# A change to a kernel

A Trainium2 kernel in raw Bass. Each change is traced through the code before it is run; then its result is given, and at the end why.

## The inputs

From the reference program:

~~~python
kernel_name = 'mk_flamingo_gated_d2_seqx_r8_2fed6c'
~~~

The reference program's inputs, by name, type and shape:

~~~text
x: float32 [8, 128, 256]
ctx_2048: float32 [8, 128, 256]
g_xattn: float32 [2]
g_ffn: float32 [2]
L0_xattn_ssm_kernel: float32 [16, 256]
L0_xattn_D: float32 [16]
L0_ffn_w_gate: float32 [256, 8]
L0_ffn_w_gate_up: float32 [8, 256, 256]
L0_ffn_w_down: float32 [8, 128, 256]
L0_ffn_w_sh_gate_up: float32 [256, 1024]
L0_ffn_w_sh_down: float32 [512, 256]
L1_ffn_w_router: float32 [256, 32]
L1_ffn_corr_bias: float32 [32]
L1_ffn_gate_w: float32 [32, 256, 176]
L1_ffn_up_w: float32 [32, 256, 176]
L1_ffn_down_w: float32 [32, 176, 256]
L1_ffn_sh_gate_w: float32 [256, 352]
L1_ffn_sh_up_w: float32 [256, 352]
L1_ffn_sh_down_w: float32 [352, 256]
~~~

## The kernel

This version passes the check below. Parts that the changes do not touch are left out, as marked.

~~~python
from contextlib import ExitStack
import numpy as np
import concourse.bass as bass
from concourse import mybir
from concourse.alu_op_type import AluOpType as ALU
F32 = mybir.dt.float32
F32R = mybir.dt.float32r
BF16 = mybir.dt.bfloat16
U32 = mybir.dt.uint32
ACT = mybir.ActivationFunctionType
AX = mybir.AxisListType
P = 128
B, S, D = 8, 128, 256
T = B * S
KT = D // P
HALF = 512
NHALF = T // HALF
HB = HALF // S
A_HEADS, A_HD = 16, 8
C_HEADS, C_HD = 16, 16
TH = P // C_HD
HQ = 4
NQ = C_HEADS // HQ
TOEP = 4
EPS = 1e-5
RSQRT_MAGIC = 0x5F3759DF
MASK = -10000.0 * C_HD ** 0.5
LOWEST = -3.0e38
EXPERTS = [8, 32]
TOPK = [2, 6]
GROUPS, GSIZE, TOPG = 8, 4, 4
HID = [128, 176]
SHARED = [4, 3]
ROUTED = [E * M // P for E, M in zip(EXPERTS, HID)]
NT = [s + r for s, r in zip(SHARED, ROUTED)]
CHUNK = 16
GU = 2 * KT * P
WCOLS = GU + D
def build(nc, a, out):
    with ExitStack() as ctx:
        def sb(name, shape, dt=F32):
            return ctx.enter_context(nc.sbuf_tensor(name, shape, dt))
        def sem(name):
            return ctx.enter_context(nc.semaphore(name))
        X = sb("X", [P, B, D])
        xh = sb("xh", [P, B, D])
        xT_hi = sb("xT_hi", [P, KT, T], F32R)
        xT_lo = sb("xT_lo", [P, KT, T], F32R)
# ... lines 49 to 58 left out
        V = sb("V", [P, B, C_HEADS, C_HD + 1])
        KBD = sb("KBD", [P, B, KT, TH, S])
        cmask = sb("cmask", [P, HQ, S], BF16)
        lag_rows = sb("lag_rows", [A_HEADS, P + D])
        skip = sb("skip", [A_HEADS, 1])
        w_raw = sb("w_raw", [P, 2, WCOLS])
        bias1 = sb("bias1", [P, EXPERTS[1]])
        wr = [sb(f"wr{n}", [P, KT, EXPERTS[n]]) for n in range(2)]
        h_hi = [sb(f"h_hi{k}", [P, T], F32R) for k in range(2)]
        h_lo = [sb(f"h_lo{k}", [P, T], F32R) for k in range(2)]
        w_hi = [sb(f"w_hi{k}", [P, WCOLS], F32R) for k in range(2)]
        w_lo = [sb(f"w_lo{k}", [P, WCOLS], F32R) for k in range(2)]
        ARENA = 15 * 1024
        arena = sb("arena", [P, ARENA])
        at = [0]
        def take(*shape):
            n = int(np.prod(shape))
            v = arena[:, at[0]:at[0] + n]
            at[0] += n
            assert at[0] <= ARENA, at[0]
            if len(shape) == 1:
                return v
            names = "abcd"[:len(shape)]
            return v.rearrange(f"p ({' '.join(names)}) -> p {' '.join(names)}", **dict(zip(names, shape)))
# ... lines 83 to 92 left out
        combT = take(T)
# ... lines 94 to 115 left out
        psum = ctx.enter_context(nc.psum_tensor("psum", [P, 8, HALF], F32))
        bank = [psum[:, k, :] for k in range(8)]
        in_x = [sem(f"in_x{h}") for h in range(NHALF)]
        in_kT, in_V, in_gates, in_small, in_kbd = (sem(n) for n in
            ("in_kT", "in_V", "in_gates", "in_small", "in_kbd"))
        in_lags, lags_ready, lags_out = sem("in_lags"), sem("lags_ready"), sem("lags_out")
        in_toep = [sem(f"in_toep{k}") for k in range(TOEP)]
        pool_const, pool_kbd0, pool_v1 = sem("pool_const"), sem("pool_kbd0"), sem("pool_v1")
        dve_step = sem("dve_step")
        act_gates = sem("act_gates")
        norm_ready = sem("norm_ready")
        xt_ready = sem("xt_ready")
        xt_out = sem("xt_out")
        xlo_ready = sem("xlo_ready")
        kv_ready, conv_done, prod_ready, conv_out = (sem(n) for n in
            ("kv_ready", "conv_done", "prod_ready", "conv_out"))
        oT_ready = sem("oT_ready")
        x_new = sem("x_new")
        names = ("logits", "logits_kept", "router_in", "router_act", "comb_ready", "comb_T", "comb_copied",
                 "comb_out", "whi_gu", "whi_d", "first_lo", "wlo_gu", "wlo_d", "gu_done", "down_done", "silu_done",
                 "sc_done", "h_done", "hhi_done", "hlo_done", "y_bank", "y_copied", "yT_ready", "x_full")
        L = [{name: sem(f"{name}{n}") for name in names} for n in range(2)]
        w_in = [[sem(f"w_in{n}_{k}") for k in range(2)] for n in range(2)]
        c_in = [[sem(f"c_in{n}_{k}") for k in range(2)] for n in range(2)]
        (xr_ready, q_T, q_out, s_ready, mx_ready, sm_ready, exp_done, pt_ready, pt_out, pv_ready, o_out) = (
            sem(n) for n in ("xr_ready", "q_T", "q_out", "s_ready", "mx_ready", "sm_ready", "exp_done",
                             "pt_ready", "pt_out", "pv_ready", "o_out"))
        c_stats = sem("c_stats")
        out_done = sem("out_done")
        comb_dram = [nc.dram_tensor("comb_rows0", (EXPERTS[0], T), F32, kind="Internal").ap(),
                     nc.dram_tensor("comb_rows1", (ROUTED[1] * P // CHUNK, T), F32, kind="Internal").ap()]
        lag_dram = nc.dram_tensor("lag_rows_dram", (A_HEADS, P + D), F32, kind="Internal").ap()
        def over(ap, *shape):
            return ap.unsqueeze(len(ap.shape)).broadcast_to([*ap.shape, shape[0]])
        XBANK = [[[5, 6], [7, 4]], [[2, 3], [5, 6]]]
        LOGITS = [5, 4]
        routed_pairs = [ROUTED[n] // 2 for n in range(2)]
        def turn(t, h):
            return 2 * h + t + 1 if isinstance(t, int) and t < 2 else 2 * t + (h + 1)
        def turn_before(t, h):
            return turn(t - 1, h) if isinstance(t, int) else 2 * t + (h - 1)
        block = ctx.enter_context(nc.Block())
        @block.sync
        def _(sp):
            sp.dma_start(lag_rows[:, P:], a["lags"]).then_inc(in_lags, 16)
            sp.dma_start(skip[:], a["skip"].unsqueeze(1)).then_inc(in_lags, 16)
            sp.dma_start(kT, a["ctx_T_rev"]).then_inc(in_kT, 16)
            sp.wait_ge(lags_ready, 2)
            sp.dma_start(lag_dram, lag_rows[:]).then_inc(lags_out, 16)
            sp.wait_ge(lags_out, 16)
            toeplitz = bass.AP(lag_dram.tensor, lag_dram.offset + 1, [[1, P], [P + D, A_HEADS], [1, D]])
            def load_toep(h, k):
                sp.dma_start(toep[k], toeplitz[:, bass.ds(h, 1), :].rearrange("p o l -> p (o l)")).then_inc(in_toep[k], 16)
            for k in range(TOEP):
                load_toep(k, k)
            with sp.Fori(1, A_HEADS // TOEP) as i:
                for k in range(TOEP):
                    sp.wait_ge(conv_done, TOEP * i + (k + 1 - TOEP))
                    load_toep(TOEP * i + k, k)
            sp.wait_ge(pool_kbd0, 1)
            for h in range(TH):
                rows = slice(h * C_HD, (h + 1) * C_HD)
                for t in range(KT):
                    sp.dma_start(KBD[rows, :, t, h, :], a["ctx_T"][t, rows]).then_inc(in_kbd, 16)
            def expert_loads(n):
                q, R = L[n], ROUTED[n]
                def weights(t, k):
                    if isinstance(t, int) and t < 2:
                        sp.wait_ge(q["first_lo"], 2 * t + 2)
                    else:
                        sp.wait_ge(q["wlo_d"], t - 1)
                    sp.dma_start(w_raw[:, k, :], a[f"w{n}"][t + 2]).then_inc(w_in[n][k], 16)
                def combine(r, k):
                    if n == 0:
                        src = comb_dram[0][r].unsqueeze(0).broadcast_to([P, T])
                        sp.dma_start(cb[k], src).then_inc(c_in[n][k], 16)
                    else:
                        c = P // CHUNK
                        src = comb_dram[1][bass.ds(r * c, c), :].unsqueeze(1).broadcast_to([c, CHUNK, T])
                        sp.dma_start(cb[k], src).then_inc(c_in[n][k], 16)
                for t in range(2):
                    weights(t, t)
                sp.wait_ge(q["comb_copied"], 2)
                if n == 0:
                    sp.dma_start(comb_dram[0], combT[0:EXPERTS[0], :]).then_inc(q["comb_out"], 16)
                else:
                    rep = HID[1] // CHUNK
                    sp.dma_start(comb_dram[1].rearrange("(e c) t -> e c t", c=rep),
                                 combT[0:EXPERTS[1], :].unsqueeze(1).broadcast_to([EXPERTS[1], rep, T])
                                 ).then_inc(q["comb_out"], 16)
                weights(2, 0)
                sp.wait_ge(q["comb_out"], 16)
                for k in range(2):
                    combine(k, k)
                for t in range(3, SHARED[n]):
                    weights(t, t % 2)
                with sp.Fori(0, routed_pairs[n] - 1) as i:
                    for k in range(2):
                        t = 2 * i + (SHARED[n] + k)
                        weights(t, (SHARED[n] + k) % 2)
                        sp.wait_ge(q["sc_done"], 4 * i + 2 * (k + 1))
                        combine(2 * i + (k + 2), k)
            expert_loads(0)
            sp.wait_ge(L[0]["wlo_d"], NT[0] - 2)
            for k in range(2):
                sp.dma_start(w_raw[:, k, :], a["w1"][k]).then_inc(w_in[1][k], 16)
            expert_loads(1)
            for q in range(B // 2):
                sp.wait_ge(x_new, 8 + q + 1)
                sp.dma_start(out[2 * q:2 * q + 2].rearrange("b s d -> s b d"), X[:, 2 * q:2 * q + 2, :]).then_inc(out_done, 16)
            sp.wait_ge(out_done, 16 * (B // 2))
        @block.gpsimd
        def _(pool):
            def diagonal(m, n):
                pool.memset(m[:], 0.0).then_inc(pool_const, 1)
                pool.wait_ge(pool_const, n)
                pool.affine_select(out=m[:], in_=m[:], compare_op=ALU.not_equal, fill=1.0,
                                   base=0, pattern=[[-1, P]], channel_multiplier=1).then_inc(pool_const, 1)
            diagonal(ident, 1)
            kT3 = kT.rearrange("p t b s -> p (t b) s")
            def key_value(h, k, first):
                if not first:
                    pool.wait_ge(conv_done, h - 1)
                src = kT3[:, :, bass.ds(h * A_HD, A_HD)]
                pool.tensor_tensor(kv[k], src.unsqueeze(3).broadcast_to([P, KT * B, A_HD, A_HD]),
                                   src.unsqueeze(2).broadcast_to([P, KT * B, A_HD, A_HD]), ALU.mult).then_inc(kv_ready, 1)
            pool.wait_ge(in_kT, 16)
            for k in range(2):
                key_value(k, k, True)
            with pool.Fori(1, A_HEADS // 2) as i:
                for k in range(2):
                    key_value(2 * i + k, k, False)
            diagonal(ident_bf, 3)
            pool.memset(cmask[:], 0.0).then_inc(pool_const, 1)
            pool.wait_ge(pool_const, 5)
            pool.affine_select(out=cmask[:], in_=cmask[:], compare_op=ALU.is_ge, fill=MASK,
                               base=0, pattern=[[0, HQ], [-1, S]], channel_multiplier=1).then_inc(pool_const, 1)
            pool.memset(KBD[:], 0.0).then_inc(pool_kbd0, 1)
            pool.wait_ge(in_V, 16)
            pool.memset(V[:, :, :, C_HD:], 1.0).then_inc(pool_v1, 1)
            for q in L:
                for t in range(2):
                    for cols, high in ((slice(0, GU), q["whi_gu"]), (slice(GU, WCOLS), q["whi_d"])):
                        pool.wait_ge(high, t + 1)
                        pool.tensor_tensor(w_lo[t][:, cols], w_raw[:, t, cols], w_hi[t][:, cols].bitcast(F32),
                                           ALU.subtract).then_inc(q["first_lo"], 1)
        @block.scalar
        def _(act):
            for h in range(NHALF):
                act.dma_start(X[:, h * HB:(h + 1) * HB, :],
                              a["x"][h * HB:(h + 1) * HB].rearrange("b s d -> s b d")).then_inc(in_x[h], 16)
            act.dma_start(gates[:], a["gates"].unsqueeze(0).broadcast_to([P, 4])).then_inc(in_gates, 16)
            act.wait_ge(in_toep[1], 16)
            for k in range(2):
                act.dma_start(w_raw[:, k, :], a["w0"][k]).then_inc(w_in[0][k], 16)
            for n in range(2):
                act.dma_start(wr[n][:], a[f"wr{n}"]).then_inc(in_small, 16)
            act.dma_start(bias1[:], a["bias1"].unsqueeze(0).broadcast_to([P, EXPERTS[1]])).then_inc(in_small, 16)
            act.dma_start(V[:], a["ctx_v"]).then_inc(in_V, 16)
            act.wait_ge(in_gates, 16)
# ... lines 276 to 279 left out
            def first_high(n):
                for t in range(2):
                    act.wait_ge(w_in[n][t], 16)
                    act.copy(w_hi[t][:, :GU], w_raw[:, t, :GU]).then_inc(L[n]["whi_gu"], 1)
                    act.copy(w_hi[t][:, GU:], w_raw[:, t, GU:]).then_inc(L[n]["whi_d"], 1)
            def experts(n, transposed):
                q, S0, N = L[n], SHARED[n], NT[n]
                def split_gu(t, k, landed=None):
                    act.wait_ge(w_in[n][k], 16 * (t // 2 + 1) if landed is None else landed)
                    act.wait_ge(q["gu_done"], turn(0, 1) if isinstance(t, int) and t == 2 else 2 * t - 2)
                    act.copy(w_hi[k][:, :GU], w_raw[:, k, :GU]).then_inc(q["whi_gu"], 1)
                def silu(t, h):
                    act.wait_ge(q["gu_done"], turn(t, h))
                    act.activation(sg[:, h * HALF:(h + 1) * HALF], bank[2 * h], ACT.Silu).then_inc(q["silu_done"], 1)
                def high(t, k, h):
                    cols = slice(h * HALF, (h + 1) * HALF)
                    act.wait_ge(q["h_done"], turn(t, h))
                    act.copy(h_hi[k][:, cols], hh[:, cols]).then_inc(q["hhi_done"], 1)
                def step(t, k, landed=None, last=False):
                    if not last:
                        split_gu(t + 1, 1 - k, landed)
                    act.wait_ge(q["down_done"], t - 1)
                    act.copy(w_hi[k][:, GU:], w_raw[:, k, GU:]).then_inc(q["whi_d"], 1)
                    for h in range(NHALF):
                        silu(t, h)
                    for h in range(NHALF):
                        high(t, k, h)
                def x_high(h):
                    for t in range(KT):
                        act.wait_ge(xt_ready, 4 * transposed + KT * h + t + 1)
                        act.copy(xT_hi[:, t, h * HALF:(h + 1) * HALF], bank[XBANK[n][h][t]]).then_inc(xt_out, 1)
                def x_whole(h):
                    for t in range(KT):
                        act.wait_ge(xlo_ready, 4 * (transposed - 1) + KT * h + t + 1)
                        act.copy(xT[:, t, h * HALF:(h + 1) * HALF], bank[XBANK[n][h][t]]).then_inc(q["x_full"], 1)
                x_high(0)
                x_whole(0)
                silu(0, 0)
                high(0, 0, 0)
                silu(1, 0)
                x_high(1)
                x_whole(1)
                high(1, 1, 0)
                silu(0, 1)
                high(0, 0, 1)
                E = EXPERTS[n]
                if n == 0:
                    act.wait_ge(q["router_in"], 1)
                    act.activation(rt[1][:, :, 0:E], rt[0][:, :, 0:E], ACT.Exp).then_inc(q["router_act"], 1)
                else:
                    act.wait_ge(q["logits"], 1)
                    act.activation(rt[1][:, :, 0:E], bank[LOGITS[n]][:, 0:B * E].rearrange("p (b e) -> p b e", b=B),
                                   ACT.Sigmoid).then_inc(q["logits_kept"], 1)
                silu(1, 1)
                high(1, 1, 1)
                split_gu(2, 0)
                step(2, 0)
                for h in range(NHALF):
                    act.wait_ge(q["comb_T"], h + 1)
                    act.copy(combT[0:E, h * HALF:(h + 1) * HALF], bank[h][0:E, :]).then_inc(q["comb_copied"], 1)
                for t in range(3, S0):
                    step(t, t % 2)
                with act.Fori(0, routed_pairs[n] - 1) as i:
                    for k in range(2):
                        step(2 * i + (S0 + k), (S0 + k) % 2, 16 * i + 16 * ((S0 + k + 1) // 2 + 1))
                step(N - 2, N % 2)
                step(N - 1, (N - 1) % 2, last=True)
                for h in range(NHALF):
                    for t in range(KT):
                        act.wait_ge(q["y_bank"], KT * h + t + 1)
# ... lines 350 to 352 left out
            def queries(b, k):
                act.wait_ge(q_T, b + 1)
                act.copy(qc[k], bank[6][:, 0:D].rearrange("p (t s) -> p t s", t=KT)).then_inc(q_out, 1)
            def exponentials(b, k, j):
                act.wait_ge(sm_ready, NQ * b + (j + 1))
                act.activation(Pm[k][j], Sm[j % 2], ACT.Exp, scale=C_HD ** -0.5).then_inc(exp_done, 1)
            def attend(b, k, last=False, ahead=True):
                for j in range(NQ):
                    act.wait_ge(pt_ready, NQ * b + (j + 1))
                    act.copy(PTs[j % 2], bank[4 + j % 2].rearrange("p (h s) -> p h s", h=HQ)).then_inc(pt_out, 1)
                    if not last:
                        exponentials(b + 1, 1 - k, j)
                    if j == 1 and ahead:
                        queries(b + 2, k)
            for b in range(2):
# ... lines 368 to 380 left out
        def _(dve):
            class Chain:
                def __init__(self):
                    self.n = 0
                def add(self, ins):
                    ins.then_inc(dve_step, 1)
                    self.n += 1
                def wait(self):
                    dve.wait_ge(dve_step, self.n)
                def link(self, ins):
                    self.add(ins)
                    self.wait()
# ... lines 393 to 395 left out
            STEPS = 13
            def statistics_step(h, m):
# ... lines 398 to 414 left out
                else:
                    chain.add(dve.scalar_tensor_tensor(out=y, in0=t, scalar=1.5, in1=y, op0=ALU.add, op1=ALU.mult))
            def statistics(h, first=0, last=STEPS):
                for m in range(first, last):
                    statistics_step(h, m)
            def batch_statistics(b):
                chain.add(dve.bn_stats(bnst[:, b, :], X[:, b, :]))
            def norm_rows(b0, b1):
                chain.wait()
                for b in range(b0, b1):
                    dve.tensor_scalar(xh[:, b, :], X[:, b, :], mv[:, b, 0:1], rstd[:, b:b + 1],
                                      ALU.subtract, ALU.mult).then_inc(norm_ready, 1)
            q3 = qT.rearrange("p t (b s) -> p (t b) s", b=B)
            def weigh(h, k, first=False):
                dve.wait_ge(conv_done, h + 1)
                if not first:
                    dve.wait_ge(conv_out, h - 1)
                y = psum[:, 4 + 2 * k:6 + 2 * k, :].rearrange("p t (b j i) -> p (t b) j i", b=B, j=A_HD)
                q = q3[:, :, bass.ds(h * A_HD, A_HD)].unsqueeze(2).broadcast_to([P, KT * B, A_HD, A_HD])
                dve.tensor_tensor(prod[k], y, q, ALU.mult).then_inc(prod_ready, 1)
            def reduce(h, k):
                dve.wait_ge(prod_ready, h + 1)
                dve.tensor_reduce(oA[:, :, bass.ds(h * A_HD, A_HD)], prod[k], AX.X, ALU.add).then_inc(conv_out, 1)
# ... lines 438 to 456 left out
            def add_pair(q, ready, gate, before):
                dve.wait_ge(ready, q + 1)
                rows = X[:, 2 * q:2 * q + 2, :].rearrange("p b d -> p (b d)")
                dve.scalar_tensor_tensor(out=rows, in0=bank[q], scalar=tgates[:, gate:gate + 1], in1=rows,
                                         op0=ALU.mult, op1=ALU.add).then_inc(x_new, 1)
                if before < 8:
                    dve.wait_ge(x_new, before + q + 1)
                    for b in (2 * q, 2 * q + 1):
                        batch_statistics(b)
# ... lines 466 to 487 left out
            def softmax_in(q, E):
                logits = bank[LOGITS[0]][:, 0:B * E].rearrange("p (b e) -> p b e", b=B)
                dve.wait_ge(q["logits"], 1)
                link(dve.tensor_reduce(rs[0], logits, AX.X, ALU.max))
                dve.tensor_tensor(rt[0][:, :, 0:E], logits, over(rs[0], E), ALU.subtract).then_inc(q["router_in"], 1)
            def route0(q):
                E, K = EXPERTS[0], TOPK[0]
                e, p, sel, c = (rt[k][:, :, 0:E] for k in (1, 2, 3, 4))
                dve.wait_ge(q["router_act"], 1)
                link(dve.tensor_reduce(rs[0], e, AX.X, ALU.add))
                link(dve.reciprocal(rs[1], rs[0]))
                link(dve.tensor_tensor(p, e, over(rs[1], E), ALU.mult))
                top_mask(p, E, K, sel)
                link(dve.tensor_tensor(c, p, sel, ALU.mult))
                link(dve.tensor_reduce(rs[0], c, AX.X, ALU.add))
                link(dve.reciprocal(rs[1], rs[0]))
                dve.tensor_tensor(comb[:, :, 0:E], c, over(rs[1], E), ALU.mult).then_inc(q["comb_ready"], 1)
            def groups1(q):
                E = EXPERTS[1]
                score, sfc = rt[1], rt[2]
                dve.wait_ge(q["logits_kept"], 1)
                link(dve.tensor_tensor(sfc, score, bias1[:].unsqueeze(1).broadcast_to([P, B, E]), ALU.add))
                pair = sfc.rearrange("p b (x y) -> p (b x) y", y=2)
                hi2, lo2 = (rt[k].rearrange("p b e -> p (b e)")[:, 0:B * GROUPS * 2] for k in (4, 5))
                chain.add(dve.tensor_tensor(hi2, pair[:, :, 0], pair[:, :, 1], ALU.max))
                chain.add(dve.tensor_tensor(lo2, pair[:, :, 0], pair[:, :, 1], ALU.min))
                chain.wait()
                hi2, lo2 = (v.rearrange("p (g y) -> p g y", y=2) for v in (hi2, lo2))
                t1, t2, t3 = (rt[k].rearrange("p b e -> p (b e)")[:, B * GROUPS * 2:B * GROUPS * 3] for k in (4, 5, 6))
                gs = rt[6].rearrange("p b e -> p (b e)")[:, 0:B * GROUPS]
                chain.add(dve.tensor_tensor(t1, hi2[:, :, 0], hi2[:, :, 1], ALU.max))
                chain.add(dve.tensor_tensor(t2, hi2[:, :, 0], hi2[:, :, 1], ALU.min))
                chain.add(dve.tensor_tensor(t3, lo2[:, :, 0], lo2[:, :, 1], ALU.max))
                chain.wait()
                link(dve.tensor_tensor(t2, t2, t3, ALU.max))
                link(dve.tensor_tensor(gs, t1, t2, ALU.add))
                top_mask(gs.rearrange("p (b g) -> p b g", b=B), GROUPS, TOPG, gmask)
                fill = rt[4].rearrange("p b e -> p (b e)")[:, 0:B * GROUPS]
                gm = gmask.rearrange("p b g -> p (b g)")
                link(dve.tensor_scalar(fill, gm, 1.0, -LOWEST, ALU.subtract, ALU.mult))
                s4 = sfc.rearrange("p b (g e) -> p (b g) e", e=GSIZE)
                link(dve.tensor_tensor(s4, s4, over(gm, GSIZE), ALU.mult))
                link(dve.tensor_tensor(s4, s4, over(fill, GSIZE), ALU.add))
            def route1(q):
                score, sfc, sel = rt[1], rt[2], rt[3]
                top_mask(sfc, EXPERTS[1], TOPK[1], sel)
                dve.tensor_tensor(comb, score, sel, ALU.mult).then_inc(q["comb_ready"], 1)
            def low(n, transposed, h):
                for t in range(KT):
                    cols = slice(h * HALF, (h + 1) * HALF)
                    dve.wait_ge(xt_out, 4 * transposed + KT * h + t + 1)
                    dve.tensor_tensor(xT_lo[:, t, cols], bank[XBANK[n][h][t]], xT_hi[:, t, cols].bitcast(F32),
                                      ALU.subtract).then_inc(xlo_ready, 1)
            def hidden(n, t, h, r=None):
                q, cols = L[n], slice(h * HALF, (h + 1) * HALF)
                dve.wait_ge(q["silu_done"], turn(t, h))
                if not isinstance(t, int) or t > 0:
                    dve.wait_ge(q["hlo_done"], turn_before(t, h))
                if r is None:
                    dve.tensor_tensor(hh[:, cols], sg[:, cols], bank[2 * h + 1], ALU.mult).then_inc(q["h_done"], 1)
                else:
                    index, slot, landed = r
                    if h == 0:
                        dve.wait_ge(c_in[n][slot], landed)
                    dve.tensor_tensor(hh[:, cols], sg[:, cols], cb[slot][:, cols], ALU.mult).then_inc(q["sc_done"], 1)
                    dve.wait_ge(q["sc_done"], 2 * index + (h + 1))
                    dve.tensor_tensor(hh[:, cols], hh[:, cols], bank[2 * h + 1], ALU.mult).then_inc(q["h_done"], 1)
            def hidden_low(n, t, k, h):
                q, cols = L[n], slice(h * HALF, (h + 1) * HALF)
                dve.wait_ge(q["hhi_done"], turn(t, h))
                dve.tensor_tensor(h_lo[k][:, cols], hh[:, cols], h_hi[k][:, cols].bitcast(F32),
                                  ALU.subtract).then_inc(q["hlo_done"], 1)
            def experts(n, transposed):
                q, S0, N = L[n], SHARED[n], NT[n]
                def split_gu(t, k):
                    dve.wait_ge(q["whi_gu"], t + 1)
                    dve.tensor_tensor(w_lo[k][:, :GU], w_raw[:, k, :GU], w_hi[k][:, :GU].bitcast(F32),
                                      ALU.subtract).then_inc(q["wlo_gu"], 1)
                def step(t, k, r=None, last=False):
                    if not last:
                        split_gu(t + 1, 1 - k)
                    dve.wait_ge(q["whi_d"], t + 1)
                    dve.tensor_tensor(w_lo[k][:, GU:], w_raw[:, k, GU:], w_hi[k][:, GU:].bitcast(F32),
                                      ALU.subtract).then_inc(q["wlo_d"], 1)
                    for h in range(NHALF):
                        hidden(n, t, h, r)
                    for h in range(NHALF):
                        hidden_low(n, t, k, h)
                hidden_low(n, 0, 0, 0)
                low(n, transposed, 1)
                hidden(n, 1, 0)
                hidden_low(n, 1, 1, 0)
                hidden(n, 0, 1)
                hidden_low(n, 0, 0, 1)
                if n == 0:
                    softmax_in(q, EXPERTS[0])
                else:
                    groups1(q)
                hidden(n, 1, 1)
                hidden_low(n, 1, 1, 1)
                split_gu(2, 0)
                (route0 if n == 0 else route1)(q)
                for t in range(2, S0):
                    step(t, t % 2)
                with dve.Fori(0, routed_pairs[n] - 1) as i:
                    for k in range(2):
                        step(2 * i + (S0 + k), (S0 + k) % 2, (2 * i + k, k, 16 * i + 16))
                for k in range(2):
                    step(N - 2 + k, (N + k) % 2, (ROUTED[n] - 2 + k, k, 16 * routed_pairs[n]), last=k == 1)
            def clear_counts():
                for c in counts[:, 0, :, 0:16], counts[:, 1, :, 0:16]:
                    chain.add(dve.memset(c, 0.0))
            clear_counts()
# ... lines 601 to 612 left out
            def normed(b, k):
                dve.tensor_scalar(xr[k], X[:, bass.ds(b, 1), :].rearrange("p o d -> p (o d)"), mv[:, bass.ds(b, 1), 0:1].rearrange("p o c -> p (o c)"), rstd[:, bass.ds(b, 1)],
                                  ALU.subtract, ALU.mult).then_inc(xr_ready, 1)
            def less_maximum(b, j, first=False):
                scores = bank[j].rearrange("p (h s) -> p h s", h=HQ)
                dve.wait_ge(s_ready, NQ * b + (j + 1))
                dve.tensor_reduce(mx[j % 2], scores, AX.X, ALU.max).then_inc(mx_ready, 1)
                dve.wait_ge(mx_ready, NQ * b + (j + 1))
                if not (first and j < 2):
                    dve.wait_ge(exp_done, NQ * b + (j - 1))
                dve.tensor_tensor(Sm[j % 2], scores, over(mx[j % 2], S), ALU.subtract).then_inc(sm_ready, 1)
            def add_heads(b):
                o = bank[7][:, 0:C_HEADS * (C_HD + 1)].rearrange("p (h c) -> p h c", h=C_HEADS)
                dve.wait_ge(pv_ready, b + 1)
                dve.reciprocal(rC[0], o[:, :, C_HD]).then_inc(o_out, 1)
                dve.wait_ge(o_out, 4 * b + 1)
                dve.tensor_scalar(rC[1], rC[0], tgates[:, 1:2], None, ALU.mult).then_inc(o_out, 1)
                dve.wait_ge(o_out, 4 * b + 2)
                dve.tensor_tensor(oC, o[:, :, 0:C_HD], over(rC[1], C_HD), ALU.mult).then_inc(o_out, 1)
                dve.wait_ge(o_out, 4 * b + 3)
                xb = X[:, bass.ds(b, 1), :].rearrange("p o d -> p (o d)")
                dve.tensor_tensor(xb, xb, oC.rearrange("p h c -> p (h c)"), ALU.add).then_inc(o_out, 1)
                dve.wait_ge(o_out, 4 * b + 4)
                dve.bn_stats(bnst[:, bass.ds(b, 1), :].rearrange("p o c -> p (o c)"), xb).then_inc(c_stats, 1)
# ... lines 637 to 643 left out
            for q in range(2):
                add_pair(2 + q, y0, 2, 4)
                for j in (2 * q, 2 * q + 1):
                    less_maximum(0, j, first=True)
            def attend(b, k, first=False, last=False, ahead=True, half=None, steps=()):
                if ahead:
                    dve.wait_ge(q_out, b + 1)
                    normed(b + 2, k)
                for j in range(NQ):
                    if not last:
                        less_maximum(b + 1, j)
                    if j == 0 and not first:
                        add_heads(b - 1)
                    for m in steps[j * len(steps) // NQ:(j + 1) * len(steps) // NQ]:
                        statistics_step(half, m)
            attend(0, 0, first=True, half=1, steps=range(STEPS))
            chain.wait()
            with dve.Fori(0, 2) as i:
                for k in range(2):
                    attend(2 * i + (1 + k), (1 + k) % 2)
            dve.wait_ge(c_stats, HB)
            attend(5, 1, half=0, steps=range(7))
            attend(6, 0, ahead=False, half=0, steps=range(7, STEPS))
            norm_rows(0, HB)
            clear_counts()
            attend(7, 1, last=True, ahead=False)
            low(1, 2, 0)
            add_heads(7)
            dve.wait_ge(c_stats, B)
            statistics(1, 0, 5)
            hidden(1, 0, 0)
            statistics(1, 5)
            norm_rows(HB, B)
            experts(1, 2)
            for q in range(B // 2):
                add_pair(q, L[1]["yT_ready"], 3, 8)
        @block.tensor
        def _(pe):
            def transpose_norm(n, h, banks):
                for t in range(KT):
                    for b in range(h * HB, (h + 1) * HB):
                        pe.wait_ge(norm_ready, B * n + b + 1)
                        c = (b - h * HB) * S
                        mm = pe.transpose(bank[banks[t]][:, c:c + S], xh[:, b, t * P:(t + 1) * P], ident[:])
                    mm.then_inc(xt_ready, 1)
            def convolve(h, slot, landed, first=False):
                k = slot % 2
                pe.wait_ge(kv_ready, h + 1)
                pe.wait_ge(in_toep[slot], landed)
                if not first:
                    pe.wait_ge(prod_ready, h - 1)
                near, far = toep[slot][:, 0:P], toep[slot][:, P:D]
                kv0, kv1 = (kv[k][:, t * B:(t + 1) * B].rearrange("p b j i -> p (b j i)") for t in range(KT))
                pe.matmul(bank[4 + 2 * k], near, kv0, start=True, stop=True)
                pe.matmul(bank[5 + 2 * k], far, kv0, start=True, stop=False)
                pe.matmul(bank[5 + 2 * k], near, kv1, start=False, stop=True).then_inc(conv_done, 1)
            convolve(0, 0, 16, first=True)
            pe.wait_ge(pool_const, 2)
            for h in range(NHALF):
                transpose_norm(0, h, [h, 2 + h])
            convolve(1, 1, 16, first=True)
            for k in range(2, TOEP):
                convolve(k, k, 16)
# ... lines 707 to 716 left out
            def experts(n, norm, transposed):
                q, S0, N, E = L[n], SHARED[n], NT[n], EXPERTS[n]
                def gate_up_half(t, k, h):
                    x = slice(h * HALF, (h + 1) * HALF)
                    for g in range(2):
                        m = 0
                        for c in range(KT):
                            w = slice((g * KT + c) * P, (g * KT + c + 1) * P)
                            for wp, xp in ((w_hi[k], xT_hi), (w_hi[k], xT_lo), (w_lo[k], xT_hi)):
                                mm = pe.matmul(bank[2 * h + g], wp[:, w], xp[:, c, x], start=m == 0, stop=m == 3 * KT - 1)
                                m += 1
                    mm.then_inc(q["gu_done"], 1)
                def left(t, h):
                    pe.wait_ge(q["silu_done"], turn_before(t, h))
                    pe.wait_ge(q["h_done"], turn_before(t, h))
                def gate_up(t, k):
                    pe.wait_ge(q["wlo_gu"], t - 1)
                    for h in range(NHALF):
                        left(t, h)
                        gate_up_half(t, k, h)
                def down_half(t, k, h, first=False, last=False):
                    pe.wait_ge(q["hlo_done"], turn(t, h))
                    x = slice(h * HALF, (h + 1) * HALF)
                    for c in range(KT):
                        w = slice(GU + c * P, GU + (c + 1) * P)
                        for m, (wp, hp) in enumerate(((w_hi[k], h_hi[k]), (w_hi[k], h_lo[k]), (w_lo[k], h_hi[k]))):
                            mm = pe.matmul(bank[4 + 2 * c + h], wp[:, w], hp[:, x], start=first and m == 0,
                                           stop=last and m == 2, skip_group_check=True)
                        if last:
                            mm.then_inc(q["y_bank"], 1)
                    return mm
                def down(t, k, first=False):
                    if isinstance(t, int) and t < 2:
                        pe.wait_ge(q["first_lo"], 2 * t + 2)
                    else:
                        pe.wait_ge(q["wlo_d"], t - 1)
                    for h in range(NHALF):
                        mm = down_half(t, k, h, first)
                    mm.then_inc(q["down_done"], 1)
                def logits(h):
                    pe.wait_ge(q["x_full"], KT * (h + 1))
                    for b in range(h * HB, (h + 1) * HB):
                        for c in range(KT):
                            mm = pe.matmul(bank[LOGITS[n]][:, b * E:(b + 1) * E], xT[:, c, b * S:(b + 1) * S], wr[n][:, c, :],
                                           start=c == 0, stop=c == KT - 1)
                    return mm
                pe.wait_ge(q["first_lo"], 1)
                pe.wait_ge(xlo_ready, 4 * (transposed - 1) + KT)
                gate_up_half(0, 0, 0)
                pe.wait_ge(in_small, 48)
                logits(0)
                pe.wait_ge(q["first_lo"], 3)
                left(1, 0)
                gate_up_half(1, 1, 0)
                transpose_norm(norm, 1, XBANK[n][1])
                pe.wait_ge(xlo_ready, 4 * transposed)
                gate_up_half(0, 0, 1)
                logits(1).then_inc(q["logits"], 1)
                left(1, 1)
                gate_up_half(1, 1, 1)
                pe.wait_ge(q["router_in" if n == 0 else "logits_kept"], 1)
                down(0, 0, first=True)
                gate_up(2, 0)
                down(1, 1)
                pe.wait_ge(q["comb_ready"], 1)
                pe.wait_ge(q["silu_done"], 5)
                pe.wait_ge(q["h_done"], 5)
                for h in range(NHALF):
                    for b in range(h * HB, (h + 1) * HB):
                        c = (b - h * HB) * S
                        mm = pe.transpose(bank[h][0:E, c:c + S], comb[:, b, 0:E], ident[:])
                    mm.then_inc(q["comb_T"], 1)
                pe.wait_ge(q["comb_copied"], 2)
                for t in range(3, S0):
                    gate_up(t, t % 2)
                    down(t - 1, (t - 1) % 2)
                with pe.Fori(0, routed_pairs[n] - 1) as i:
                    for k in range(2):
                        gate_up(2 * i + (S0 + k), (S0 + k) % 2)
                        down(2 * i + (S0 + k - 1), (S0 + k - 1) % 2)
                def to_rows(h):
                    pe.wait_ge(q["y_copied"], KT * (h + 1))
                    for p in range(h * HB // 2, (h + 1) * HB // 2):
                        for b in (2 * p, 2 * p + 1):
                            for t in range(KT):
                                c = (b % 2) * D + t * P
                                mm = pe.transpose(bank[p][:, c:c + P], yT[:, t, b * S:(b + 1) * S], ident[:])
                        mm.then_inc(q["yT_ready"], 1)
                gate_up(N - 2, N % 2)
                down(N - 3, (N - 3) % 2)
                gate_up(N - 1, (N - 1) % 2)
                pe.wait_ge(q["wlo_d"], N - 2)
                for h in range(NHALF):
                    down_half(N - 2, N % 2, h)
                    if h == 1:
                        to_rows(0)
                    down_half(N - 1, (N - 1) % 2, h, last=True)
                to_rows(1)
            transpose_norm(1, 0, XBANK[0][0])
            experts(0, 1, 1)
            def queries(b, k):
                pe.wait_ge(xr_ready, b + 1)
                if not isinstance(b, int) or b > 0:
                    pe.wait_ge(q_out, b)
                for t in range(KT):
                    mm = pe.transpose(bank[6][:, t * S:(t + 1) * S], xr[k][:, t * P:(t + 1) * P], ident[:])
                mm.then_inc(q_T, 1)
            def scores(b, k, j, first=False):
                if j == 0:
                    pe.wait_ge(q_out, b + 1)
                if first:
                    pe.wait_ge(x_new, 4 + j + 1)
                else:
                    pe.wait_ge(sm_ready, NQ * b + (j + 1 - NQ))
                t, h = j // (NQ // KT), HQ * (j % (NQ // KT))
                pe.matmul(bank[j], ident_bf[:], cmask[:].rearrange("p h s -> p (h s)"), start=True, stop=False)
                pe.matmul(bank[j], qc[k][:, t, :], KBD[:, bass.ds(b, 1), t, h:h + HQ, :].rearrange("p o h s -> p (o h s)"),
                          start=False, stop=True).then_inc(s_ready, 1)
            def values(b, j, wait_out=True):
                pe.wait_ge(pt_out, NQ * b + (j + 1))
                if j == 0 and wait_out:
                    pe.wait_ge(o_out, 4 * b - 1)
                for h in range(HQ):
                    head = HQ * j + h
                    c = head * (C_HD + 1)
                    mm = pe.matmul(bank[7][:, c:c + C_HD + 1], PTs[j % 2][:, h, :],
                                   V[:, bass.ds(b, 1), head, :].rearrange("p o c -> p (o c)"), start=True, stop=True)
                if j == NQ - 1:
                    mm.then_inc(pv_ready, 1)
            def attend(b, k, first=False, last=False, ahead=True):
                for j in range(NQ):
                    if not last:
                        scores(b + 1, 1 - k, j)
                    pe.wait_ge(exp_done, NQ * b + (j + 1))
                    if not (first and j < 2):
                        pe.wait_ge(pt_out, NQ * b + (j - 1))
                    for h in range(HQ):
                        mm = pe.transpose(bank[4 + j % 2][:, h * S:(h + 1) * S], Pm[k][j][:, h, :], ident[:])
                    mm.then_inc(pt_ready, 1)
                    if j == 1 and ahead:
                        queries(b + 2, k)
                    if j > 0:
                        values(b, j - 1, wait_out=not first)
                    elif not first:
                        values(b - 1, NQ - 1)
                    if last and j == 2:
                        transpose_norm(2, 0, XBANK[1][0])
# ... lines 864 to 878 left out
            experts(1, 2, 2)
def _pack(gate, up, down):
    n = gate.shape[1] // P
    g, u = (w.reshape(KT, P, n, P).transpose(2, 1, 0, 3).reshape(n, P, KT * P) for w in (gate, up))
    return np.concatenate([g, u, down.reshape(n, P, D)], axis=2)
def _flat(w):
    return w.transpose(1, 0, 2).reshape(D, -1)
# ... lines 886 to 910 left out
def kernel(**inputs):
# ... lines 912 to 915 left out
    for name, v in _lay_out({k: np.asarray(v) for k, v in inputs.items()}).items():
        v = np.ascontiguousarray(v)
        arrays[f"in_{name}_dram"] = v
        args[name] = nc.dram_tensor(f"in_{name}_dram", v.shape, mybir.dt.from_np(v.dtype), kind="ExternalInput").ap()
    out = nc.dram_tensor("out_0_dram", (B, S, D), F32, kind="ExternalOutput").ap()
# ... lines 921 to 924 left out
~~~

## The check

Each version is built for the chip and then run in the instruction-level simulator with its race detector on. The run must end, and the outputs must be finite and agree with the reference within bounds. A version can fail by a data race, a semaphore race, a deadlock, NaN or inf, wrong values, a read of memory that it has not written, or a refusal by the build. The simulator fills memory that was never written with NaN and refuses most reads of bytes that still belong to an earlier tile. The race detector takes semaphore waits and drains, with what follows from them, as order. Queue order serves between TensorE's matmuls and transposes, except in the row-tile case below; on another engine it does not order a compute instruction's write after an earlier compute instruction's read, whatever the distance. It also counts as data races, when nothing orders them, two engines on one PSUM bank and 32-partition quadrant, reads included; two matmuls from different row tiles of one tiling mode into one bank and quadrant; and two Pool instructions in which different Q7 cores both read or both write the same 16 partitions, the cores being counted from each operand's start partition. A wait on an engine's compute instruction covers its earlier compute instructions. Most reads of SBUF or PSUM bytes last written under another tensor's name are refused, padding included.

## Change 1, to the kernel above

~~~diff
--- before.py
+++ after.py
@@ -33,6 +33,7 @@
 SHARED = [4, 3]
 ROUTED = [E * M // P for E, M in zip(EXPERTS, HID)]
 NT = [s + r for s, r in zip(SHARED, ROUTED)]
+FIRST = 3
 CHUNK = 16
 GU = 2 * KT * P
 WCOLS = GU + D
@@ -141,6 +142,7 @@
             sem(n) for n in ("xr_ready", "q_T", "q_out", "s_ready", "mx_ready", "sm_ready", "exp_done",
                              "pt_ready", "pt_out", "pv_ready", "o_out"))
         c_stats = sem("c_stats")
+        comb_rest = sem("comb_rest")
         out_done = sem("out_done")
         comb_dram = [nc.dram_tensor("comb_rows0", (EXPERTS[0], T), F32, kind="Internal").ap(),
                      nc.dram_tensor("comb_rows1", (ROUTED[1] * P // CHUNK, T), F32, kind="Internal").ap()]
@@ -180,10 +182,10 @@
             def expert_loads(n):
                 q, R = L[n], ROUTED[n]
                 def weights(t, k):
-                    if isinstance(t, int) and t < 2:
+                    if isinstance(t, int) and t < FIRST:
                         sp.wait_ge(q["first_lo"], 2 * t + 2)
                     else:
-                        sp.wait_ge(q["wlo_d"], t - 1)
+                        sp.wait_ge(q["wlo_d"], t + (1 - FIRST))
                     sp.dma_start(w_raw[:, k, :], a[f"w{n}"][t + 2]).then_inc(w_in[n][k], 16)
                 def combine(r, k):
                     if n == 0:
@@ -200,13 +202,17 @@
                     sp.dma_start(comb_dram[0], combT[0:EXPERTS[0], :]).then_inc(q["comb_out"], 16)
                 else:
                     rep = HID[1] // CHUNK
-                    sp.dma_start(comb_dram[1].rearrange("(e c) t -> e c t", c=rep),
-                                 combT[0:EXPERTS[1], :].unsqueeze(1).broadcast_to([EXPERTS[1], rep, T])
-                                 ).then_inc(q["comb_out"], 16)
+                    def store(e0, e1, done):
+                        sp.dma_start(comb_dram[1][e0 * rep:e1 * rep].rearrange("(e c) t -> e c t", c=rep),
+                                     combT[e0:e1, :].unsqueeze(1).broadcast_to([e1 - e0, rep, T])).then_inc(done, 16)
+                    store(0, 2, q["comb_out"])
                 weights(2, 0)
                 sp.wait_ge(q["comb_out"], 16)
                 for k in range(2):
                     combine(k, k)
+                if n == 1:
+                    store(2, EXPERTS[1], comb_rest)
+                    sp.wait_ge(comb_rest, 16)
                 for t in range(3, SHARED[n]):
                     weights(t, t % 2)
                 with sp.Fori(0, routed_pairs[n] - 1) as i:
@@ -216,7 +222,7 @@
                         sp.wait_ge(q["sc_done"], 4 * i + 2 * (k + 1))
                         combine(2 * i + (k + 2), k)
             expert_loads(0)
-            sp.wait_ge(L[0]["wlo_d"], NT[0] - 2)
+            sp.wait_ge(L[0]["wlo_d"], NT[0] - FIRST)
             for k in range(2):
                 sp.dma_start(w_raw[:, k, :], a["w1"][k]).then_inc(w_in[1][k], 16)
             expert_loads(1)
@@ -245,20 +251,25 @@
             with pool.Fori(1, A_HEADS // 2) as i:
                 for k in range(2):
                     key_value(2 * i + k, k, False)
+            def first_low(n, tiles):
+                q = L[n]
+                for t in tiles:
+                    k = t % 2
+                    for cols, high in ((slice(0, GU), q["whi_gu"]), (slice(GU, WCOLS), q["whi_d"])):
+                        pool.wait_ge(high, t + 1)
+                        pool.tensor_tensor(w_lo[k][:, cols], w_raw[:, k, cols], w_hi[k][:, cols].bitcast(F32),
+                                           ALU.subtract).then_inc(q["first_lo"], 1)
             diagonal(ident_bf, 3)
             pool.memset(cmask[:], 0.0).then_inc(pool_const, 1)
             pool.wait_ge(pool_const, 5)
             pool.affine_select(out=cmask[:], in_=cmask[:], compare_op=ALU.is_ge, fill=MASK,
                                base=0, pattern=[[0, HQ], [-1, S]], channel_multiplier=1).then_inc(pool_const, 1)
-            pool.memset(KBD[:], 0.0).then_inc(pool_kbd0, 1)
             pool.wait_ge(in_V, 16)
             pool.memset(V[:, :, :, C_HD:], 1.0).then_inc(pool_v1, 1)
-            for q in L:
-                for t in range(2):
-                    for cols, high in ((slice(0, GU), q["whi_gu"]), (slice(GU, WCOLS), q["whi_d"])):
-                        pool.wait_ge(high, t + 1)
-                        pool.tensor_tensor(w_lo[t][:, cols], w_raw[:, t, cols], w_hi[t][:, cols].bitcast(F32),
-                                           ALU.subtract).then_inc(q["first_lo"], 1)
+            first_low(0, range(2))
+            pool.memset(KBD[:], 0.0).then_inc(pool_kbd0, 1)
+            first_low(0, range(2, FIRST))
+            first_low(1, range(FIRST))
         @block.scalar
         def _(act):
             for h in range(NHALF):
@@ -322,6 +333,7 @@
                 high(1, 1, 0)
                 silu(0, 1)
                 high(0, 0, 1)
+                split_gu(2, 0)
                 E = EXPERTS[n]
                 if n == 0:
                     act.wait_ge(q["router_in"], 1)
@@ -332,7 +344,6 @@
                                    ACT.Sigmoid).then_inc(q["logits_kept"], 1)
                 silu(1, 1)
                 high(1, 1, 1)
-                split_gu(2, 0)
                 step(2, 0)
                 for h in range(NHALF):
                     act.wait_ge(q["comb_T"], h + 1)
@@ -566,9 +577,10 @@
                 def step(t, k, r=None, last=False):
                     if not last:
                         split_gu(t + 1, 1 - k)
-                    dve.wait_ge(q["whi_d"], t + 1)
-                    dve.tensor_tensor(w_lo[k][:, GU:], w_raw[:, k, GU:], w_hi[k][:, GU:].bitcast(F32),
-                                      ALU.subtract).then_inc(q["wlo_d"], 1)
+                    if not isinstance(t, int) or t >= FIRST:
+                        dve.wait_ge(q["whi_d"], t + 1)
+                        dve.tensor_tensor(w_lo[k][:, GU:], w_raw[:, k, GU:], w_hi[k][:, GU:].bitcast(F32),
+                                          ALU.subtract).then_inc(q["wlo_d"], 1)
                     for h in range(NHALF):
                         hidden(n, t, h, r)
                     for h in range(NHALF):
@@ -585,7 +597,6 @@
                     groups1(q)
                 hidden(n, 1, 1)
                 hidden_low(n, 1, 1, 1)
-                split_gu(2, 0)
                 (route0 if n == 0 else route1)(q)
                 for t in range(2, S0):
                     step(t, t % 2)
@@ -664,9 +675,9 @@
             dve.wait_ge(c_stats, HB)
             attend(5, 1, half=0, steps=range(7))
             attend(6, 0, ahead=False, half=0, steps=range(7, STEPS))
+            attend(7, 1, last=True, ahead=False)
             norm_rows(0, HB)
             clear_counts()
-            attend(7, 1, last=True, ahead=False)
             low(1, 2, 0)
             add_heads(7)
             dve.wait_ge(c_stats, B)
@@ -730,7 +741,7 @@
                     pe.wait_ge(q["silu_done"], turn_before(t, h))
                     pe.wait_ge(q["h_done"], turn_before(t, h))
                 def gate_up(t, k):
-                    pe.wait_ge(q["wlo_gu"], t - 1)
+                    pe.wait_ge(q["wlo_gu"], t + (1 - FIRST))
                     for h in range(NHALF):
                         left(t, h)
                         gate_up_half(t, k, h)
@@ -746,10 +757,10 @@
                             mm.then_inc(q["y_bank"], 1)
                     return mm
                 def down(t, k, first=False):
-                    if isinstance(t, int) and t < 2:
+                    if isinstance(t, int) and t < FIRST:
                         pe.wait_ge(q["first_lo"], 2 * t + 2)
                     else:
-                        pe.wait_ge(q["wlo_d"], t - 1)
+                        pe.wait_ge(q["wlo_d"], t + (1 - FIRST))
                     for h in range(NHALF):
                         mm = down_half(t, k, h, first)
                     mm.then_inc(q["down_done"], 1)
@@ -776,8 +787,10 @@
                 gate_up_half(1, 1, 1)
                 pe.wait_ge(q["router_in" if n == 0 else "logits_kept"], 1)
                 down(0, 0, first=True)
-                gate_up(2, 0)
-                down(1, 1)
+                pe.wait_ge(q["first_lo"], 5)
+                for h in range(NHALF):
+                    left(2, h)
+                    gate_up_half(2, 0, h)
                 pe.wait_ge(q["comb_ready"], 1)
                 pe.wait_ge(q["silu_done"], 5)
                 pe.wait_ge(q["h_done"], 5)
@@ -786,6 +799,7 @@
                         c = (b - h * HB) * S
                         mm = pe.transpose(bank[h][0:E, c:c + S], comb[:, b, 0:E], ident[:])
                     mm.then_inc(q["comb_T"], 1)
+                down(1, 1)
                 pe.wait_ge(q["comb_copied"], 2)
                 for t in range(3, S0):
                     gate_up(t, t % 2)
@@ -805,7 +819,7 @@
                 gate_up(N - 2, N % 2)
                 down(N - 3, (N - 3) % 2)
                 gate_up(N - 1, (N - 1) % 2)
-                pe.wait_ge(q["wlo_d"], N - 2)
+                pe.wait_ge(q["wlo_d"], N - 1 + (1 - FIRST))
                 for h in range(NHALF):
                     down_half(N - 2, N % 2, h)
                     if h == 1:
~~~

### Trace

1. Hunks in order.
   - `FIRST = 3` is added, along with the semaphore `comb_rest`.
   - SP `weights`: the `first_lo` form covers t < 3, and later tiles wait for `wlo_d` at t - 2.
   - SP layer 1: the `comb_dram[1]` write is cut into `store(0, 2)` and `store(2, 32)`.
   - The SP wait before layer 1's loads becomes NT[0] - 3.
   - Pool: `first_low` covers tiles 0, 1 and 2, and the KBD memset moves behind layer 0's first two tiles.
   - ACT: `split_gu(2, 0)` moves before the router activation.
   - DVE: `split_gu(2, 0)` is gone, `step(2)` skips its down split, and `norm_rows`/`clear_counts` move behind `attend(7)`.
   - PE: `wlo_gu` and `wlo_d` thresholds fall by one, tile 2's gate/up waits `first_lo` 5, and `down(1, 1)` moves behind the comb transposes.

2. Counts. Pool increments `first_lo` twice a tile, so tile 2 gives 5 (gate/up) and 6 (down). DVE's first `wlo_gu` and `wlo_d` are now for tile 3. NT = [4 + 8, 3 + 44] = [12, 47]. Tile t ≥ 3 needs count t - 2, and the totals are 9 and 44. The tail wait `N - 1 + (1 - FIRST)` is N - 3, which is 9 or 44, and the layer change waits for 9. These agree.

3. Does Pool overwrite `w_lo[0]` for tile 2 too soon? The gate/up part waits `whi_gu` 3. ACT gives that after `gu_done` ≥ turn(0, 1) = 3, which is the end of `gate_up_half(0, 0, 1)`. The down part waits `whi_d` 3, given in `step(2, 0)` after `act.wait_ge(q["down_done"], t - 1)`, which is 1. Both slots are free by then. Pool operands are SBUF only. Next, `weights(2, 0)` waits `first_lo` 6 before replacing the raw tile, so Pool's read is covered.

4. Can the KBD order form a cycle? Pool's first two tiles wait for ACT's `first_high(0)`, whose weights ACT itself loads. The call to `first_high(0)` lies in left-out lines. After it comes `pool_kbd0`, then SP's KBD loads, then `weights(0, 0)`, then ACT's `split_gu(2, 0)` at `w_in` 32. Pool needs `whi_gu` 3 only after the memset. No printed wait closes a cycle.

5. Does ACT's earlier `split_gu(2, 0)` block the router? It waits for `gu_done` 3 and tile 2's landing. PE issues `gate_up_half(0, 0, 1)` before `logits(1)` with no wait on router work, and SP needs only `first_lo` 2. Progress holds in both layers.

6. PE's transposes before `down(1, 1)`: they need `comb_ready`, `silu_done` 5 and `h_done` 5. ACT reaches silu(2, 0) with `gu_done` 4 and `down_done` 1, both given earlier. DVE's routing does not wait for down(1). Bank 0 and 1 readers of tile 2's first half are finished at counts 5. ACT's step(3) needs `down_done` 2, and PE issues down(1) before waiting for `comb_copied`. This holds.

7. Layer 0 downs. S0 = 4, so `for t in range(3, S0)` calls `down(2, 0)` with a Python integer: 2 < FIRST, hence `first_lo` ≥ 6. The Fori then begins at down(3), which needs `wlo_d` 1. Correct.

8. Layer 1 downs. S0 = 3, so `range(3, 3)` is empty. The Fori calls `down(2 * i + (S0 + k - 1), ...)`. At i = 0, k = 0 that is tile 2, but t is a loop expression. The test `isinstance(t, int) and t < FIRST` is false, and PE waits `wlo_d` ≥ 2 + (1 - 3) = 0, which is always met. Before the change that wait was for 1, on DVE's split of tile 2. Now the writer of tile 2's `w_lo[0][:, GU:]` is Pool, with `first_lo` 6.

9. Does another wait carry Pool's sixth increment to PE? Before this down:
   - PE directly waits `first_lo` 5, which covers only the gate/up instruction.
   - `gate_up(3)` waits `wlo_gu` 1. DVE gives it after `whi_gu` 4, which ACT gives after `w_in[1][1]` 32, and SP issued that load after `first_lo` 4.
   - `left(3, h)` needs silu/h counts 5 and 6, from ACT and DVE work on tile 2.
   - `down_half` waits `hlo_done` 5 or 6. DVE gives these after `hhi_done`. ACT's `high(2)` comes after its `whi_d` copy, so `w_hi[0]` is ordered, but neither engine waits for Pool's low part.
   - DVE's `step(2)` skips its `whi_d` block entirely.
   - `comb_copied` 2 follows ACT's transposed copies, again without `first_lo`.

   SP does wait for `first_lo` 6 in `weights(2, 0)`. Its products, tile 4 and the combine rows through `c_in`, are first waited for in ACT's and DVE's step(3), behind the increments PE uses. Nothing carries the sixth increment.

10. The consequence: PE reads `w_lo[0]`, columns GU onward, as the third matmul operand of `down_half(2, 0, 0)`, and Pool's write of those bytes is unordered with it. The Trainium skill's overview page says engines run independently and meet only through semaphores. Pool may often finish in time, so the values may come out right, yet the missing order remains.

11. Later tiles: loop tile 3 has `wlo_d` 1, a middle loop tile 20 has 18, and the last ones use 44. DVE's tile 4 overwrite of the gate/up half follows `gu_done` 6, which follows PE's wait at 5. SP's loop weights start at t = 3 with `wlo_d` 1. Only tile 2 of layer 1 is uncovered.

12. The split store: rep = 11, so the first part writes rows 0 to 21. `combine(0)` and `combine(1)` read rows 0 to 15, after `comb_out` 16. The rest, rows 22 to 351, is disjoint from those reads, and `comb_rest` 16 is waited for before `combine(2)` reads rows 16 to 23. This closes.

13. Moved `norm_rows`: DVE's `attend(7)` runs only `add_heads(6)`, needing `pv_ready` 7 from PE's `values(6, 3)` at j = 0. PE's `transpose_norm(2, 0)` waits at j = 2, later. No cycle. `add_heads(6)` touches batch 6, while the norm covers batches 0 to 3. The definition of `counts` is left out, so nothing is concluded from it.

14. Weighing: the deadlock, counting and DRAM suspicions close. The fault found is the trivial `wlo_d` ≥ 0 for tile 2 in layer 1, leaving Pool's write and PE's read unordered on every schedule as the detector sees it. The forecast is a data race on `w_lo[0]` columns GU onward.

Verdict before the run: it fails with a data race (chance of passing: 4 in 100).

### Result

The version failed with a data race.

~~~text
RaceCondition: Single-core race (core 0)
READ(w_lo0) without proper synchronization with prior op WRITE(w_lo0) which is Pool instruction #41, but this READ is only synchronized with Pool instructions through #40.
Prior Instruction I-345 :  PL TensorTensor wait:S[whi_d1]>=3 out=[dt.float32r@w_lo0_set+512:[[768, 128], [1, 256]]] in=[dt.float32@w_raw_set+512:[[1536, 128], [1, 256]], dt.float32@w_hi0_set+512:[[768, 128], [1, 256]]] op=AluOpType.subtract  update:S[first_lo1]++1
Current Instruction I-3518 :  PE Matmult out=[dt.float32@psum_set+2048:[[4096, 128], [1, 512]]] in=[dt.float32r@h_hi0_set:[[1024, 128], [1, 512]], dt.float32r@w_lo0_set+512:[[768, 128], [1, 128]]] start_tensor_calc=False stop_tensor_calc=False tile_size=(128, 128) tile_position=(0, 0) 
~~~

## Trying a fix

Steps 8 and 9 already found it. The message's write is Pool instruction #41, gated by `whi_d1` 3 and giving the sixth `first_lo1`; its read is PE I-3518 in layer 1's `down` of tile 2. Step 9's direct wait of 5 leaves PE synchronized only through #40.

~~~diff
--- before.py
+++ after.py
@@ -805,4 +805,5 @@
                     gate_up(t, t % 2)
                     down(t - 1, (t - 1) % 2)
+                pe.wait_ge(q["first_lo"], 2 * FIRST)
                 with pe.Fori(0, routed_pairs[n] - 1) as i:
                     for k in range(2):
~~~

PE now waits for `first_lo` 6 before its loop, so Pool's down part precedes the read, and through `down_done` 3 also the later overwrites of slot 0. Pool needs only `whi_d` 3, which ACT gives before the `comb_copied` 2 that PE already awaited, so no cycle forms. Layer 0 repeats a met wait. The remaining risk is a fault later in layer 1, such as in the split store, though its counts agree. Chance of passing: 90 in 100.

The patched version passed the check.

The run confirms that no race or deadlock is left in the check; the patched version was not run on a chip. The patch cures the fault and keeps every line of the change. It orders slightly more than the read needs: PE's wait stands ahead of `gate_up(3)`, which does not read tile 2's down columns. The loop's own `wlo_d` threshold of 0 remains, covered by the new wait. No hunk was tested alone.

## Why change 1 failed

The rule that decides is that engines run in parallel and synchronize only through semaphores, from the Trainium skill's overview page. A wait of PE, direct or through a chain of other engines' waits, had to carry Pool's sixth `first_lo` increment, and none did. Before the change DVE wrote tile 2's down part, and `down` waited for `wlo_d` ≥ t - 1, which is 1 even for the loop's expression. A chip could be harmed too: PE could read tile 0's low part, still in that slot. That is not run.

The trace in hindsight. The forecast was right. Steps 8 and 9 decided it: the threshold of 0 for the loop's tile 2, then the search for another carrier of the sixth `first_lo` increment, which found none. Step 4 leans on the left-out call of `first_high(0)`, and step 13 leaves `counts` open. The pass of the patched version, which keeps the moved KBD memset, the split store, the later `down(1, 1)` and the moved `norm_rows`, settles these doubts for the check.

To carry over. When one tile's producer moves to another engine and the consumer picks its semaphore by `isinstance(t, int)`, evaluate the first loop trip for each layer's constants. A wait threshold that comes out as 0 orders nothing.
